# A change to a kernel

A Trainium2 kernel in raw Bass. Each change is traced through the code before it is run; then its result is given, and at the end why.

## The inputs

From the reference program:

~~~python
kernel_name = 'mk_macaron_d1_jaxref_r8_6e67dc'
_drawn_inputs = setup_inputs
def setup_inputs(seed: int=0):
    np.random.seed(seed)
    _w = jnp.asarray
    def _L0_attn_setup():
        import jax, jax.numpy as jnp
        import numpy as np
        import math
        B, S, D_IN, D_KQ, D_OUT = (4, 256, 128, 128, 128)
        key = jax.random.key(seed)
        ks = jax.random.split(key, 7)
        sc = 0.02
        return {'x': jax.random.normal(ks[0], (B, S, D_IN), jnp.float32), 'Wq': jax.random.normal(ks[1], (D_KQ, D_IN), jnp.float32) * sc, 'bq': jax.random.normal(ks[2], (D_KQ,), jnp.float32) * sc, 'Wk': jax.random.normal(ks[3], (D_KQ, D_IN), jnp.float32) * sc, 'bk': jax.random.normal(ks[4], (D_KQ,), jnp.float32) * sc, 'Wv': jax.random.normal(ks[5], (D_OUT, D_IN), jnp.float32) * sc, 'bv': jax.random.normal(ks[6], (D_OUT,), jnp.float32) * sc}
    _L0_attn_in = _L0_attn_setup()
    def _L0_ffn_setup():
        import jax, jax.numpy as jnp
        import numpy as np
        N_HEADS = 4
        key = jax.random.key(seed)
        k1, k2, k3, k4 = jax.random.split(key, 4)
        dmodel, n_experts, expert_size = (128, 64, 128)
        B, S = (4, 256)
        x = jax.random.normal(k1, (B, S, dmodel), dtype=jnp.float32)
        expert_sel = jax.random.normal(k2, (n_experts, dmodel), dtype=jnp.float32) * dmodel ** (-0.5)
        keys = jax.random.normal(k3, (n_experts, dmodel, expert_size), dtype=jnp.float32) * dmodel ** (-0.5)
        values = jax.random.normal(k4, (n_experts, expert_size, dmodel), dtype=jnp.float32) * (n_experts * expert_size) ** (-0.5)
        return {'x': x, 'expert_sel': expert_sel, 'keys': keys, 'values': values}
    _L0_ffn_in = _L0_ffn_setup()
    _d = {'L0_attn_x': _L0_attn_in['x'], 'L0_attn_Wq': _L0_attn_in['Wq'], 'L0_attn_bq': _L0_attn_in['bq'], 'L0_attn_Wk': _L0_attn_in['Wk'], 'L0_attn_bk': _L0_attn_in['bk'], 'L0_attn_Wv': _L0_attn_in['Wv'], 'L0_attn_bv': _L0_attn_in['bv'], 'L0_ffn_expert_sel': _L0_ffn_in['expert_sel'], 'L0_ffn_keys': _L0_ffn_in['keys'], 'L0_ffn_values': _L0_ffn_in['values']}
    _x0 = _d['L0_attn_x']
    _d['L0_attn_x'] = jax.random.normal(jax.random.fold_in(jax.random.key(seed), 1), (4, 1024, 128), dtype=_x0.dtype)
    del _x0
    return _d
def setup_inputs(seed=0):
    import zlib
    import numpy as np
    out = dict(_drawn_inputs(seed))
    spreads = {}
    factors = {'L0_attn_Wq': 8.0, 'L0_attn_bq': 22.081, 'L0_attn_Wk': 8.0, 'L0_attn_bk': 64.0}
    for name, (base, spread) in spreads.items():
        noise = np.random.default_rng([zlib.crc32(name.encode()), seed]).standard_normal(out[name].shape)
        drawn = base * np.exp(spread * noise) if base else spread * noise
        out[name] = jnp.asarray(drawn.astype(out[name].dtype))
    for name, factor in factors.items():
        out[name] = (out[name] * factor).astype(out[name].dtype)
    return out
~~~

## The kernel

This version passes the check below. Parts that the changes do not touch are left out, as marked.

~~~python
import concourse.bass as bass
from concourse import mybir
from contextlib import ExitStack
import math
class SelfSync:
    def __init__(self, eng, sem):
        self.eng, self.sem, self.count, self.loop_part = eng, sem, 0, None
    def did(self, instruction):
        instruction.then_inc(self.sem, 1)
        self.count += 1
    def wait(self):
        self.eng.wait_ge(self.sem, self.count if self.loop_part is None else self.loop_part + self.count)
def moe_attention_macaron_kernel(nc, x, Wq, bq, Wk, bk, Wv, bv, expert_sel, keys, values, out):
    fp32, bf16 = mybir.dt.float32, mybir.dt.bfloat16
    i32, u32 = mybir.dt.int32, mybir.dt.uint32
    ALU, ACT, AX = mybir.AluOpType, mybir.ActivationFunctionType, mybir.AxisListType
    P = 128
    B, S, D = x.shape
    E = keys.shape[0]
    TOP = 4
    NT = B * S // P
    HALVES = 2
    HT = NT // HALVES
    ROUTES = 2 * HALVES
    CH = 4
    RC = HT // CH
    BT = S // P
    BC = BT // CH
    SG = 4
    NG = -(-(HT * TOP + E - 1) // SG)
    SLOTS = NG * SG * P
    UN = 4
    YR = 8
    LAG = UN // 2
    EPS = 1e-5
    SCALE = 1.0 / math.sqrt(D)
    NEVER = -3.0e38
    LOGIT_CAP = 17.5
    ROUTE_BASE = [0, RC, 2 * RC + 2 * BC, 3 * RC + 4 * BC]
    ATT_BASE = [2 * RC, 3 * RC + 2 * BC]
# ... lines 41 to 43 left out
    with ctx:
        def sb(name, shape, dt=fp32):
            return ctx.enter_context(nc.sbuf_tensor(name, shape, dt))
        def pb(name, shape, dt=fp32):
            return ctx.enter_context(nc.psum_tensor(name, shape, dt))
        def sem(name):
            return ctx.enter_context(nc.semaphore(name))
        Xs = [nc.dram_tensor(f"sorted_in_{h}", [SLOTS, D], fp32).ap() for h in range(HALVES)]
        Ys = [nc.dram_tensor(f"sorted_out_{h}", [SLOTS, D], fp32).ap() for h in range(HALVES)]
        Xs_g = [a.rearrange("(g q p) d -> g p q d", q=SG, p=P) for a in Xs]
        Ys_g = [a.rearrange("(g q p) d -> g p q d", q=SG, p=P) for a in Ys]
        res = sb("res", [P, NT, D])
# ... lines 56 to 63 left out
        yg = sb("yg", [P, YR, TOP, D])
# ... lines 65 to 67 left out
        before = sb("before", [P, P], bf16)
# ... lines 69 to 90 left out
        QT = sb("QT", [P, 2, S])
        KT = sb("KT", [P, 2, S])
        V = xin[:, :, :, :].rearrange("p u q d -> p (u q) d").rearrange("p (a b) d -> p a b d", a=2)
        Pm = sb("Pm", [P, 2, S])
        PT = sb("PT", [P, 2, S])
# ... lines 96 to 104 left out
        pair = prod[:, 0:E // 2 * 2 * CH // HT, :].rearrange("p e t -> p (e t)").bitcast(bf16).rearrange("p (j e t) -> p j e t", j=2, e=E)
# ... lines 106 to 114 left out
        gate = sb("gate", [P, NT, TOP])
# ... lines 116 to 125 left out
        bank23 = pb("bank23", [P, 2, 512])
        bank45 = pb("bank45", [P, 2, 512])
        bank67 = pb("bank67", [P, 2, 512])
        def turned_place(r, c):
            if r < HALVES:
                return bank01[:, c % 2, :]
            return bank45[:, 0, :] if c == 2 else bank01[:, 1, :]
        def logits_place(r, c):
            if r < HALVES:
                return bank23[:, c % 2, :]
            return (bank45, bank67)[c % 2][:, 1, :]
# ... lines 137 to 167 left out
        owner_ready = sem("owner_ready")
        rank_mm = sem("rank_mm")
        pos_ready = sem("pos_ready")
# ... lines 171 to 180 left out
        gathered = [sem(f"gathered{s}") for s in range(2)]
        combined = sem("combined")
# ... lines 183 to 191 left out
        dve_self = sem("dve_self")
        out_stored = sem("out_stored")
        block = ctx.enter_context(nc.Block())
        def tile_of(buf, t):
            return buf[:, bass.ds(t, 1), :].rearrange("p o d -> p (o d)")
        def skewed(eng, r, step, lo=-2):
            for g in range(lo, 0):
                step(g, r * NG + g, g)
            if r == 0:
                for g in range(UN):
                    step(g, g, g)
            first_turn = 1 if r == 0 else 0
            with eng.Fori(first_turn, NG // UN - 1) as i:
                for u in range(UN):
                    step(None, i * UN + (r * NG + u), u)
            for g in range(NG - UN, NG):
                step(g, r * NG + g, g)
        @block.sync
        def _(sp):
            for c in range(NT // CH):
                sp.dma_start(res[:, c * CH:(c + 1) * CH, :], x_t[:, c * CH:(c + 1) * CH, :]).then_inc(x_in[c], 16)
            sp.wait_ge(zero_ready, 1)
            rows = P * zero.shape[1] // D
# ... lines 215 to 221 left out
            for r in range(ROUTES):
                h = r % HALVES
                n0 = r * NG
                def load(g, n, s):
                    if not isinstance(n, int) or n >= UN:
                        sp.wait_ge(slots_turned, n - (UN - 1))
                    sp.dma_start(xin[:, s, :, :], Xs_g[h][bass.ds(g, 1)].rearrange("o p q d -> (o p) q d")
                                 if not isinstance(g, int) else Xs_g[h][g]).then_inc(xin_loaded[s], 16)
                def store(g, n, s):
                    sp.wait_ge(y_ready, n + 1)
                    sp.dma_start(Ys_g[h][bass.ds(g, 1)].rearrange("o p q d -> (o p) q d")
                                 if not isinstance(g, int) else Ys_g[h][g],
                                 yout[:, s, :, :]).then_inc(y_stored[s], 16)
                sp.wait_ge(scattered[h], 16 * TOP * HT * (r // HALVES + 1))
                if r >= HALVES:
                    sp.wait_ge(combined, HT * (r - HALVES + 1))
                    sp.wait_ge(z_added, 2 * BT * (NT // HT))
                for g in range(UN + 2):
# ... lines 240 to 249 left out
            for c in range(NT // CH):
                sp.wait_ge(combined, NT + (c + 1) * CH)
                sp.dma_start(out_t[:, c * CH:(c + 1) * CH, :], res[:, c * CH:(c + 1) * CH, :]).then_inc(out_stored, 16)
            sp.wait_ge(out_stored, 16 * (NT // CH))
        @block.gpsimd
        def _(gp):
# ... lines 256 to 263 left out
            for buf, op, fill, step, mult, n in (
# ... lines 265 to 267 left out
                nc.gpsimd.affine_select(out=buf[:, :], in_=buf[:, :], compare_op=op, fill=fill, base=0,
                                        pattern=[[step, n]], channel_multiplier=mult).then_inc(const_ready, 1)
            nc.gpsimd.memset(restart[:, :, 0:1], 0.0).then_inc(const_ready, 1)
            nc.gpsimd.memset(ones_b[:, :], 1.0).then_inc(const_ready, 1)
# ... lines 272 to 275 left out
            def scatter(r):
# ... lines 277 to 281 left out
                for t in range(h * HT, (h + 1) * HT):
                    if t % CH == 0:
                        gp.wait_ge(pos_ready, r * RC + t % HT // CH + 1)
                    for k in range(TOP):
                        nc.gpsimd.indirect_dma_start(
                            out=Xs[h], out_offset=bass.IndirectOffsetOnAxis(ap=pos[:, t, k:k + 1], axis=0),
                            in_=xln[:, t, :], in_offset=None).then_inc(scattered[h], 16)
            def gather(r):
# ... lines 290 to 292 left out
                for t in range(HT):
                    m = r * HT + t
                    if m >= 2:
                        gp.wait_ge(gathered[m % 2], 16 * TOP * (m // 2))
                    if m >= YR:
                        gp.wait_ge(combined, m - YR + 1)
                    for k in range(TOP):
                        nc.gpsimd.indirect_dma_start(
                            out=yg[:, m % YR, k, :], out_offset=None, in_=Ys[h],
                            in_offset=bass.IndirectOffsetOnAxis(ap=pos[:, h * HT + t, k:k + 1], axis=0),
                        ).then_inc(gathered[m % 2], 16)
            for f in range(2):
                scatter(2 * f)
# ... lines 306 to 309 left out
        def _(pe):
            def turn_sel():
                pe.wait_ge(sel_loaded, 16)
                nc.tensor.transpose(bank67[:, 0, 0:E], w_in[0:E, 3, :], ident[0:E, 0:E]).then_inc(sel_turned, 1)
            def turn_weights():
                pe.wait_ge(w_loaded, 16 * 6)
                pe.wait_ge(owner_ready, 1)
                for j in range(3):
                    last = nc.tensor.transpose(bank67[:, 0, j * P:(j + 1) * P], w_in[:, j, :], ident[:, :])
                last.then_inc(w_turned, 1)
            def turn_chunk(idx, to, tile0):
                pe.wait_ge(normed, idx + 1)
                if idx >= 2:
                    pe.wait_ge(nT_ready, idx - 1)
                for q in range(CH):
                    last = nc.tensor.transpose(to[:, q * P:(q + 1) * P], xln[:, tile0 + q, :], ident[:, :])
                last.then_inc(turned, 1)
            def route_turn(r, c):
                turn_chunk(ROUTE_BASE[r] + c, turned_place(r, c), (r % HALVES) * HT + c * CH)
            def route_logits(r, c):
                pe.wait_ge(nT_ready, ROUTE_BASE[r] + c + 1)
                if r * RC + c >= 2:
                    pe.wait_ge(logits_out, r * RC + c - 1)
                to = logits_place(r, c)
                for q in range(CH):
                    last = nc.tensor.matmul(to[:, q * E:(q + 1) * E], nT[:, c % 2, q * P:(q + 1) * P],
                                            wT[:, 3, 0:E], start=True, stop=True)
                last.then_inc(chunk_mm, 1)
            def route(r):
                if r >= HALVES:
                    route_turn(r, RC - 1)
                    route_logits(r, RC - 1)
                else:
                    if r == 0:
                        pe.wait_ge(const_ready, 11)
                    for c in range(RC + 1):
                        if c < RC:
                            route_turn(r, c)
                        if r == 0 and c == 0:
                            turn_sel()
                            pe.wait_ge(sel_ready, 1)
                        if c >= 1:
                            route_logits(r, c - 1)
                if r == 1:
                    pe.wait_ge(w_ready, 1)
                pe.wait_ge(runs_ready, r + 1)
                nc.tensor.matmul(bank67[0:E, 0, 0:1], runs[:, :, HT - 1], ones_b[:, 0:1],
                                 start=True, stop=True).then_inc(cnt_mm, 1)
                eh = E // 2
                for j in range(2):
                    nc.tensor.matmul(bank45[:, j, :], before[:, :], mask[:, j * eh:(j + 1) * eh, :].rearrange("p e t -> p (e t)"),
                                     start=True, stop=False)
                    nc.tensor.matmul(bank45[:, j, :], ones_b[:, :], runs[:, j * eh:(j + 1) * eh, :].rearrange("p e t -> p (e t)"),
                                     start=False, stop=False)
                pe.wait_ge(tiles_ready, r + 1)
                nc.tensor.matmul(bank67[0:E, 0, 0:1], upto[:, :], tiles_b[:, :], start=True, stop=True).then_inc(end_mm, 1)
                pe.wait_ge(start_ready, r + 1)
                nc.tensor.matmul(bank67[0:1, 1, 0:NG * SG], ones_b[0:E, 0:1], past[:, :],
                                 start=True, stop=True).then_inc(owner_mm, 1)
                for j in range(2):
                    last = nc.tensor.matmul(bank45[:, j, :].rearrange("p (e t) -> p e t", t=HT), tile_rows[:, :],
                                            start_d[:, j * eh:(j + 1) * eh].unsqueeze(2).to_broadcast([E, eh, HT]),
                                            start=False, stop=True)
                last.then_inc(rank_mm, 1)
            def experts(r):
                h = r % HALVES
                regs = [pe.alloc_register(f"pe_owner{r}_{q}") for q in range(SG)]
                pe.wait_ge(owner_ready, r + 1)
                pe.wait_ge(pos_ready, (r + 1) * RC)
                if r == 0:
                    pe.wait_ge(vals_loaded, 16)
                def turn(n, s, u):
                    pe.wait_ge(xin_loaded[u], u_count(n, u))
                    if not isinstance(n, int) or n >= 2:
                        pe.wait_ge(sxT_ready, n - 1)
                    for q in range(SG):
                        last = nc.tensor.transpose(bank01[:, s, q * P:(q + 1) * P], xin[:, u, q, :], ident[:, :])
                    last.then_inc(slots_turned, 1)
                def u_count(n, u):
                    return (n - u) * (16 // UN) + 16 if not isinstance(n, int) else 16 * (n // UN + 1)
                def first(n, s, u):
                    pe.wait_ge(sxT_ready, n + 1)
                    pe.wait_ge(keys_staged, n + 1)
                    if not isinstance(n, int) or n >= 2:
                        pe.wait_ge(h_ready, n - 1)
                    for q in range(SG):
                        last = nc.tensor.matmul(bank23[:, s, q * P:(q + 1) * P], wk[:, u, q, :],
                                                sxT[:, s, q * P:(q + 1) * P], start=True, stop=True)
                    last.then_inc(h_mm, 1)
                def second(n, s, g):
                    pe.load(regs, owner[0:1, h, bass.ds(g * SG, SG)])
                    pe.wait_ge(h_ready, n + 1)
                    if not isinstance(n, int) or n >= 2:
                        pe.wait_ge(y_ready, n - 1)
                    for q in range(SG):
                        e = pe.snap(regs[q], min_val=0, max_val=E - 1)
                        last = nc.tensor.matmul(bank45[:, s, q * D:(q + 1) * D], hT[:, s, q * P:(q + 1) * P],
                                                vals_sb[:, bass.ds(e, 1), :].rearrange("p o d -> p (o d)"),
                                                start=True, stop=True)
                    last.then_inc(y_mm, 1)
                def step(g, n, u):
                    if g is None or g + 2 < NG:
                        turn(n + 2, u % 2, (u + 2) % UN)
                    if g is None or (g >= -1 and g + 1 < NG):
                        first(n + 1, (u + 1) % 2, (u + 1) % UN)
                    if g is None or g >= 0:
                        second(n, u % 2, n - r * NG)
                skewed(pe, r, step)
            def attend(pair):
                base = ATT_BASE[pair]
                place = ((bank45[:, 0, :], bank45[:, 1, :], bank67[:, 0, :]),
                         (bank67[:, 1, :], bank23[:, 0, :], bank23[:, 1, :]))
                def project(c):
                    n = 2 * BC * pair + c
                    pe.wait_ge(nT_ready, base + c + 1)
                    if c >= 2:
                        pe.wait_ge(q_ready, n - 1)
                        pe.wait_ge(k_ready, n - 1)
                        pe.wait_ge(v_ready, n - 1)
                    to_q, to_k, to_v = place[c % 2]
                    nc.tensor.matmul(to_q, wT[:, 0, :], nT[:, c % 2, :], start=True, stop=True).then_inc(q_mm, 1)
                    nc.tensor.matmul(to_k, wT[:, 1, :], nT[:, c % 2, :], start=True, stop=True).then_inc(k_mm, 1)
                    for q in range(CH):
                        last = nc.tensor.matmul(to_v[:, q * D:(q + 1) * D], nT[:, c % 2, q * P:(q + 1) * P],
                                                wT[:, 2, :], start=True, stop=True)
                    last.then_inc(chunk_mm, 1)
# ... lines 436 to 441 left out
                def scores(j):
                    z, row, i = pair * 2 * BT + j, j // BT, j % BT
                    if j == 0:
                        pe.wait_ge(q_ready, 2 * BC * (pair + 1))
                        pe.wait_ge(k_ready, 2 * BC * (pair + 1))
                        pe.wait_ge(v_ready, 2 * BC * (pair + 1))
                    if j >= 2:
                        pe.wait_ge(exp_ready, z - 1)
# ... lines 450 to 459 left out
                def turn_probs(j):
                    z, i = pair * 2 * BT + j, j % BT
                    pe.wait_ge(exp_ready, z + 1)
                    if z >= 1:
                        pe.wait_ge(pT_ready, z)
                    for n in range(i + 1):
                        last = nc.tensor.transpose(bank01[:, n // 4, (n % 4) * P:(n % 4 + 1) * P],
                                                   Pm[:, j % 2, n * P:(n + 1) * P], ident[:, :])
                    last.then_inc(p_turned, 1)
                def weigh(j):
                    z, row, i = pair * 2 * BT + j, j // BT, j % BT
                    pe.wait_ge(pT_ready, z + 1)
                    if z >= 2:
                        pe.wait_ge(z_added, z - 1)
                    for n in range(i + 1):
                        last = nc.tensor.matmul(bank23[:, j % 2, 0:D], PT[:, j % 2, n * P:(n + 1) * P], V[:, row, n, :],
                                                start=(n == 0), stop=(n == i))
                    last.then_inc(z_mm, 1)
# ... lines 478 to 481 left out
                for j in range(2 * BT):
                    if j in (BT + 2, BT + 3):
                        pe.wait_ge(logits_out, r * RC + j - BT - 1)
                    if j + 2 < 2 * BT:
                        scores(j + 2)
# ... lines 487 to 492 left out
                    weigh(j)
                    if j == BT:
                        route_turn(r, 0)
                    if j == BT + 1:
                        route_logits(r, 0)
                        route_turn(r, 1)
                    if j == 2 * BT - 2:
                        route_turn(r, 2)
                route_logits(r, 2)
            route(0)
            turn_weights()
            route(1)
            experts(0)
            experts(1)
# ... lines 507 to 513 left out
        def _(act):
# ... lines 515 to 522 left out
            def sel_out():
                act.wait_ge(sel_turned, 1)
                nc.scalar.copy(wT[:, 3, 0:E], bank67[:, 0, 0:E]).then_inc(sel_ready, 1)
            def weights_out():
                act.wait_ge(w_loaded, 16 * 6)
                nc.scalar.mul(bq_s[:, :], bq_c[:, :], SCALE)
                act.wait_ge(w_turned, 1)
                nc.scalar.copy(wT[:, 0:3, :], bank67[:, 0, 0:3 * P].rearrange("p (j n) -> p j n", j=3)).then_inc(w_ready, 1)
            def inverse_spread(idx, c):
                act.wait_ge(stats_ready, idx + 1)
                nc.scalar.activation(lnv[:, c, :], var[:, c, :], ACT.Ln, bias=eps_c[:, 0:1]).then_inc(ln_ready, 1)
                act.wait_ge(ln_ready, idx + 1)
                nc.scalar.activation(rstd[:, c, :], lnv[:, c, :], ACT.Exp, scale=-0.5).then_inc(rstd_ready, 1)
            def normalise(idx, c, tile0):
                act.wait_ge(shift_ready, idx + 1)
                for q in range(CH):
                    last = nc.scalar.activation(xln[:, tile0 + q, :], res[:, tile0 + q, :], ACT.Identity,
                                                bias=shift[:, c, q:q + 1], scale=rstd[:, c, q:q + 1])
                last.then_inc(normed, 1)
            def copy_turned(idx, c, place):
                act.wait_ge(turned, idx + 1)
                if idx >= 2:
                    act.wait_ge(chunk_mm, idx - 1)
                nc.scalar.copy(nT[:, c, :], place).then_inc(nT_ready, 1)
            def norm_steps(base, chunks, tile0, after=None, once=None):
                for c in range(chunks + 2):
                    if c < chunks:
                        inverse_spread(base + c, c % 2)
                    if 0 <= c - 1 < chunks:
                        normalise(base + c - 1, (c - 1) % 2, tile0 + (c - 1) * CH)
                    if c == 1 and once is not None:
                        once()
                    if 0 <= c - 2:
                        copy_turned(base + c - 2, (c - 2) % 2, bank01[:, (c - 2) % 2, :])
                        if after is not None:
                            after(c - 2)
            def route_part(r, c, part):
                idx = ROUTE_BASE[r] + c
                if part == 0:
                    inverse_spread(idx, c % 2)
                elif part == 1:
                    normalise(idx, c % 2, (r % HALVES) * HT + c * CH)
                else:
                    copy_turned(idx, c % 2, turned_place(r, c))
            def route(r):
                h = r % HALVES
                if r < HALVES:
                    norm_steps(ROUTE_BASE[r], RC, h * HT, once=sel_out if r == 0 else None)
                else:
                    route_part(r, RC - 1, 0)
                    route_part(r, RC - 1, 1)
                    route_part(r, RC - 1, 2)
                act.wait_ge(top_ready, (r + 1) * RC)
                if r >= 1:
                    act.wait_ge(gates_ready, r)
                nc.scalar.activation(ge[:, :, :], top[:, :, 0:TOP], ACT.Exp, scale=-1.0).then_inc(gate_exp, 1)
            def experts(r):
                def step(g, n, u):
                    if g is None or g + 2 < NG:
                        m = n + 2
                        act.wait_ge(slots_turned, m + 1)
                        if not isinstance(m, int) or m >= 2:
                            act.wait_ge(h_mm, m - 1)
                        nc.scalar.copy(sxT[:, u % 2, :], bank01[:, u % 2, :]).then_inc(sxT_ready, 1)
                    if g is None or (g >= -1 and g + 1 < NG):
                        m = n + 1
                        act.wait_ge(h_mm, m + 1)
                        if not isinstance(m, int) or m >= 2:
                            act.wait_ge(y_mm, m - 1)
                        nc.scalar.activation(hT[:, (u + 1) % 2, :], bank23[:, (u + 1) % 2, :], ACT.Relu).then_inc(h_ready, 1)
                    if g is None or g >= 0:
                        act.wait_ge(y_mm, n + 1)
                        if not isinstance(n, int):
                            act.wait_ge(y_stored[u % 2], n * 8 - 8 * (u % 2))
                        elif n >= 2:
                            act.wait_ge(y_stored[u % 2], 16 * (n // 2))
                        nc.scalar.copy(yout[:, u % 2, :, :].rearrange("p q d -> p (q d)"), bank45[:, u % 2, :]).then_inc(y_ready, 1)
                skewed(act, r, step)
            def attend(pair):
                score_bank = (bank45, bank67)
                place = ((bank45[:, 0, :], bank45[:, 1, :]), (bank67[:, 1, :], bank23[:, 0, :]))
                def project_out(c):
                    n = 2 * BC * pair + c
                    row, half = c // BC, c % BC
                    to_q, to_k = place[c % 2]
                    act.wait_ge(q_mm, n + 1)
                    nc.scalar.activation(QT[:, row, half * 512:(half + 1) * 512], to_q, ACT.Identity,
                                         bias=bq_s[:, 0:1], scale=SCALE).then_inc(q_ready, 1)
                    act.wait_ge(k_mm, n + 1)
                    nc.scalar.activation(KT[:, row, half * 512:(half + 1) * 512], to_k, ACT.Identity,
                                         bias=bk_c[:, 0:1]).then_inc(k_ready, 1)
                act.wait_ge(scattered[pair], 16 * TOP * HT)
                norm_steps(ATT_BASE[pair], 2 * BC, pair * HT, lambda c: project_out(c - 1) if c else None)
                project_out(2 * BC - 1)
                def exps(j):
                    z, i = pair * 2 * BT + j, j % BT
                    act.wait_ge(max_ready, z + 1)
                    if z >= 2:
                        act.wait_ge(p_turned, z - 1)
                    if z >= 4:
                        act.wait_ge(z_added, z - 3)
                    w = (i + 1) * P
                    nc.scalar.activation(Pm[:, j % 2, 0:w], score_bank[j % 2][:, :, :].rearrange("p a n -> p (a n)")[:, 0:w],
                                         ACT.Exp, bias=nmax[:, j % 2, :], accum_out=rowsum[:, j % 4, :]).then_inc(exp_ready, 1)
                def probs_out(j):
                    z, i = pair * 2 * BT + j, j % BT
                    act.wait_ge(p_turned, z + 1)
                    if z >= 2:
                        act.wait_ge(z_mm, z - 1)
                    if z == 0:
                        act.wait_ge(filled[HALVES - 1], 16 * (SLOTS * D // (P * zero.shape[1])))
                    w = (i + 1) * P
                    nc.scalar.copy(PT[:, j % 2, 0:w], bank01[:, :, :].rearrange("p a n -> p (a n)")[:, 0:w]).then_inc(pT_ready, 1)
                along = {BT - 3: ((0, 0),), BT - 2: ((0, 1),), BT - 1: ((1, 0),), BT: ((0, 2), (1, 1)),
                         BT + 1: ((1, 2),), BT + 4: ((2, 0),), BT + 5: ((2, 1),), 2 * BT - 2: ((2, 2),)}
                exps(0)
                exps(1)
                probs_out(0)
                for j in range(2 * BT):
                    if j + 1 < 2 * BT:
                        probs_out(j + 1)
                    if j + 2 < 2 * BT:
                        exps(j + 2)
                    for c, part in along.get(j, ()):
                        route_part(HALVES + pair, c, part)
# ... lines 648 to 659 left out
        def _(dve):
            me = SelfSync(dve, dve_self)
            nc.vector.memset(zero, 0.0).then_inc(zero_ready, 1)
            def spread(idx, c, tile0):
                for q in range(CH):
                    me.did(nc.vector.bn_stats(stats[:, c, q, :], res[:, tile0 + q, :]))
                me.wait()
                even, odd = stats[:, c, :, 1], stats[:, c, :, 4]
                me.did(nc.vector.tensor_tensor(msum[:, c, :], even, odd, ALU.add))
                me.did(nc.vector.tensor_tensor(mdif[:, c, :], even, odd, ALU.subtract))
                me.did(nc.vector.tensor_tensor(dev2[:, c, :], stats[:, c, :, 2], stats[:, c, :, 5], ALU.add))
                me.wait()
                me.did(nc.vector.tensor_scalar(mean[:, c, :], msum[:, c, :], -0.5, None, ALU.mult))
                me.did(nc.vector.scalar_tensor_tensor(mdif2[:, c, :], mdif[:, c, :], 0.25, mdif[:, c, :], ALU.mult, ALU.mult))
                me.wait()
                nc.vector.scalar_tensor_tensor(var[:, c, :], dev2[:, c, :], 1.0 / D, mdif2[:, c, :],
                                               ALU.mult, ALU.add).then_inc(stats_ready, 1)
            def shifts(idx, c):
                dve.wait_ge(rstd_ready, idx + 1)
                nc.vector.tensor_tensor(shift[:, c, :], mean[:, c, :], rstd[:, c, :], ALU.mult).then_inc(shift_ready, 1)
            def take(r, c):
                dve.wait_ge(chunk_mm, ROUTE_BASE[r] + c + 1)
                nc.vector.tensor_scalar(lg[:, c * CH:(c + 1) * CH, :], logits_place(r, c)[:, 0:CH * E].rearrange("p (q e) -> p q e", e=E),
                                        LOGIT_CAP, -100.0, ALU.min, ALU.max).then_inc(logits_out, 1)
            def pick(r, c):
                dve.wait_ge(logits_out, r * RC + c + 1)
                for t in range(c * CH, (c + 1) * CH):
                    last = nc.vector.max(top[:, t, :], lg[:, t, :])
                last.then_inc(top_ready, 1)
                dve.wait_ge(top_ready, r * RC + c + 1)
                for t in range(c * CH, (c + 1) * CH):
                    me.did(nc.vector.max_index(topi[:, t, :], top[:, t, :], lg[:, t, :]))
            def mark(c):
                ts = slice(c * CH, (c + 1) * CH)
                me.wait()
                me.did(nc.vector.tensor_copy(topb[:, :, :], topi[:, ts, 0:TOP].rearrange("p t k -> p k t")))
                me.wait()
                me.did(nc.vector.tensor_tensor(hot[:, :, :, :], iota_e[:, :, ts].unsqueeze(1).to_broadcast([P, TOP, E, CH]),
                                               topb[:, :, :].unsqueeze(2).to_broadcast([P, TOP, E, CH]), ALU.is_equal))
                me.wait()
                me.did(nc.vector.tensor_tensor(pair, hot[:, 0:2, :, :], hot[:, 2:4, :, :], ALU.add))
                me.wait()
                me.did(nc.vector.tensor_tensor(mask[:, :, ts], pair[:, 0, :, :], pair[:, 1, :, :], ALU.add))
            def route(r):
                h = r % HALVES
                if r < HALVES:
                    for s in range(RC + 4):
                        if s < RC:
                            dve.wait_ge(x_in[h * RC + s], 16)
                            spread(ROUTE_BASE[r] + s, s % 2, h * HT + s * CH)
                        if 0 <= s - 1 < RC:
                            shifts(ROUTE_BASE[r] + s - 1, (s - 1) % 2)
# ... lines 712 to 731 left out
                nc.vector.tensor_tensor_scan(runs[:, :, :].rearrange("p e t -> p (e t)"), restart[:, :, :].rearrange("p e t -> p (e t)"),
                                             mask[:, :, :].rearrange("p e t -> p (e t)"), 0.0,
                                             ALU.mult, ALU.add).then_inc(runs_ready, 1)
                dve.wait_ge(cnt_mm, r + 1)
                me.did(nc.vector.tensor_scalar(cnt_i[:, :], bank67[0:E, 0, 0:1], float(P - 1), None, ALU.add))
                me.wait()
                me.did(nc.vector.tensor_scalar(cnt_s[:, :], cnt_i[:, :], P.bit_length() - 1, None, ALU.arith_shift_right))
                me.wait()
                nc.vector.tensor_copy(tiles_b[:, :], cnt_s[:, :]).then_inc(tiles_ready, 1)
                dve.wait_ge(tiles_ready, r + 1)
                dve.wait_ge(end_mm, r + 1)
                me.did(nc.vector.tensor_copy(end_c[:, :], bank67[0:E, 0, 0:1]))
                me.wait()
                me.did(nc.vector.tensor_tensor(start_c[:, :], end_c[:, :], tiles_b[:, :], ALU.subtract))
                me.did(nc.vector.tensor_scalar(past[:, :], iota_j[:, :], end_c[:, 0:1], None, ALU.is_ge))
                me.wait()
                nc.vector.tensor_scalar(start_d[:, :], ident[0:E, 0:E], start_c[:, 0:1], None, ALU.mult).then_inc(start_ready, 1)
                dve.wait_ge(owner_mm, r + 1)
                nc.vector.tensor_scalar(owner[0:1, h, :], bank67[0:1, 1, 0:NG * SG], float(E - 1), None, ALU.min).then_inc(owner_ready, 1)
                dve.wait_ge(rank_mm, r + 1)
                for c in range(RC):
# ... lines 753 to 755 left out
                    me.wait()
                    for t in range(c * CH, (c + 1) * CH):
                        me.did(nc.vector.max(slot[:, t, :], prod[:, :, t]))
                    me.wait()
                    nc.vector.tensor_scalar(pos[:, h * HT + c * CH:h * HT + (c + 1) * CH, :], slot[:, ts, 0:TOP], 1.0, None,
                                            ALU.subtract).then_inc(pos_ready, 1)
                dve.wait_ge(gate_exp, r + 1)
                me.did(nc.vector.tensor_scalar(ge[:, :, :], ge[:, :, :], 1.0, 2.0, ALU.add, ALU.mult))
                full = [P, HT, TOP, TOP]
                me.did(nc.vector.tensor_tensor(above[:, :, :, :], topi[:, :, 0:TOP].unsqueeze(2).to_broadcast(full),
                                               topi[:, :, 0:TOP].unsqueeze(3).to_broadcast(full), ALU.is_gt))
                me.wait()
                me.did(nc.vector.reciprocal(gk[:, :, :], ge[:, :, :]))
# ... lines 769 to 775 left out
                me.wait()
                nc.vector.tensor_reduce(gate[:, h * HT:(h + 1) * HT, :], gsel[:, :, :, :], AX.X, ALU.add).then_inc(gates_ready, 1)
                dve.wait_ge(gates_ready, r + 1)
            def combine(m, tile, s, ring=None):
                if isinstance(m, int):
                    dve.wait_ge(gathered[s], 16 * TOP * (m // 2 + 1))
                    rows = yg[:, m % YR, :, :]
                else:
                    dve.wait_ge(gathered[s], m * (16 * TOP // 2) + (2 - s) * (16 * TOP // 2))
                    rows = yg[:, bass.ds(ring, 1), :, :].rearrange("p o k d -> p (o k) d")
                for k in range(TOP):
                    ins = nc.vector.scalar_tensor_tensor(
                        tile_of(res, tile), rows[:, k, :], gate[:, bass.ds(tile, 1), k:k + 1].rearrange("p o d -> p (o d)"),
                        tile_of(res, tile), ALU.mult, ALU.add)
                    if k < TOP - 1:
                        me.did(ins)
                        me.wait()
                    else:
                        ins.then_inc(combined, 1)
            def experts(r):
                h = r % HALVES
                regs = [dve.alloc_register(f"dve_owner{r}_{q}") for q in range(2 * SG)]
                dve.wait_ge(owner_ready, r + 1)
                if r == 0:
                    dve.wait_ge(keys_loaded, 16)
                def stage(n, s, g):
                    if s % 2 == 0:
                        dve.load(regs, owner[0:1, h, bass.ds(g * SG, 2 * SG)])
                    if not isinstance(n, int) or n >= UN:
                        dve.wait_ge(h_mm, n - (UN - 1))
                    for q in range(SG):
                        e = dve.snap(regs[s % 2 * SG + q], min_val=0, max_val=E - 1)
                        last = nc.vector.tensor_copy(wk[:, s, q, :], keys_sb[:, bass.ds(e, 1), :].rearrange("p o d -> p (o d)"))
                    last.then_inc(keys_staged, 1)
                def step(g, n, u):
                    if g is None or g + 2 < NG:
                        stage(n + 2, (u + 2) % UN, n - r * NG + 2)
                    if h == 1 and u % 2 == 1 and (g is None or g >= 0):
                        tile_after(g, n, u)
                def tile_after(g, n, u):
                    if g is None:
                        t = loop_turn[0] * (UN // 2) + (u // 2 - LAG)
                        combine(t + (r - 1) * HT, t, (u // 2 - LAG) % 2, t % YR)
                    elif g // 2 >= LAG:
                        t = g // 2 - LAG
                        combine((r - 1) * HT + t, t, t % 2)
                loop_turn = [None]
                first_turn = 1 if r == 0 or h == 1 else 0
                for g in range(-2, first_turn * UN):
                    step(g, r * NG + g, g)
                turns = NG // UN - 1 - first_turn
                per_turn = (UN // 2) * (TOP - 1) if h == 1 else 0
                n_before = me.count
                with dve.Fori(first_turn, first_turn + turns) as i:
                    loop_turn[0] = i
                    me.loop_part = i * per_turn - first_turn * per_turn if per_turn else None
                    for u in range(UN):
                        step(None, i * UN + (r * NG + u), u)
                me.loop_part = None
                assert me.count - n_before == per_turn
                me.count += per_turn * (turns - 1)
                for g in range(NG - UN, NG):
                    step(g, r * NG + g, g)
                if h == 1:
                    for t in range(HT - LAG, HT):
                        combine((r - 1) * HT + t, t, t % 2)
            def attend(pair, between):
                dve.wait_ge(combined, (pair + 1) * HT)
                place_v = (bank67[:, 0, :], bank23[:, 1, :])
                def values_out(c):
                    n = 2 * BC * pair + c
                    dve.wait_ge(chunk_mm, ATT_BASE[pair] + c + 1)
                    nc.vector.tensor_tensor(V[:, c // BC, (c % BC) * CH:(c % BC + 1) * CH, :],
                                            place_v[c % 2].rearrange("p (q d) -> p q d", d=D),
                                            bv_r[:, :].unsqueeze(1).to_broadcast([P, CH, D]), ALU.add).then_inc(v_ready, 1)
                for c in range(2 * BC + 2):
                    if c < 2 * BC:
                        spread(ATT_BASE[pair] + c, c % 2, pair * HT + c * CH)
                    if 0 <= c - 1 < 2 * BC:
                        shifts(ATT_BASE[pair] + c - 1, (c - 1) % 2)
                between(-2)
                for c in range(2 * BC):
                    values_out(c)
                between(-1)
                def largest(j):
                    dve.wait_ge(s_mm, pair * 2 * BT + j + 1)
                    src = (bank45, bank67)[j % 2][:, :, :].rearrange("p a n -> p (a n)")
                    nc.vector.tensor_reduce(nmax[:, j % 2, :], src[:, 0:(j % BT + 1) * P], AX.X, ALU.max,
                                            negate=True).then_inc(max_ready, 1)
                r = HALVES + pair
                def alongside(j):
                    def spread_chunk(c):
                        dve.wait_ge(z_added, (pair * RC + c + 1) * CH)
                        spread(ROUTE_BASE[r] + c, c % 2, pair * HT + c * CH)
                    if j == BT - 4:
# ... lines 871 to 877 left out
                    elif j == BT + 1:
                        take(r, 0)
                    elif j == BT + 2:
                        take(r, 1)
                        pick(r, 0)
                    elif j == BT + 3:
                        spread_chunk(2)
                        mark(0)
                    elif j == BT + 4:
                        shifts(ROUTE_BASE[r] + 2, 0)
                        pick(r, 1)
                    elif j == BT + 5:
                        mark(1)
                largest(0)
                largest(1)
                for j in range(2 * BT):
                    z = pair * 2 * BT + j
                    if j + 2 < 2 * BT:
                        largest(j + 2)
# ... lines 897 to 901 left out
                    nc.vector.scalar_tensor_tensor(res[:, z, :], bank23[:, j % 2, 0:D], rinv[:, j % 2, :], res[:, z, :],
                                                   ALU.mult, ALU.add).then_inc(z_added, 1)
                    between(j)
                    alongside(j)
                dve.wait_ge(z_added, 2 * BT * (pair + 1))
            done = [0]
            def combine_next(upto_n):
                while done[0] < min(upto_n, HT):
                    m = HT + done[0]
                    combine(m, m, m % 2)
                    done[0] += 1
            route(0)
            route(1)
            experts(0)
            experts(1)
            attend(0, lambda j: combine_next(2 * j + 5 if j < 0 else 3 + (j + 1) * 3 // 4))
            route(2)
            combine_next(HT)
            attend(1, lambda j: None)
            route(3)
            experts(2)
            experts(3)
            for t in range(HT):
                combine(3 * HT + t, HT + t, t % 2)
_INS = ['L0_attn_x', 'L0_attn_Wq', 'L0_attn_bq', 'L0_attn_Wk', 'L0_attn_bk', 'L0_attn_Wv', 'L0_attn_bv',
        'L0_ffn_expert_sel', 'L0_ffn_keys', 'L0_ffn_values']
def kernel(**inputs):
    import numpy as _np
# ... lines 930 to 934 left out
    for name in _INS:
        a = _np.ascontiguousarray(inputs[name])
        arrays[f"in_{name}_dram"] = a
        args.append(nc.dram_tensor(f"in_{name}_dram", a.shape, _mybir.dt.from_np(a.dtype), kind="ExternalInput").ap())
    shape = inputs['L0_attn_x'].shape
    out = nc.dram_tensor("out_0_dram", shape, _mybir.dt.float32, kind="ExternalOutput").ap()
# ... lines 941 to 944 left out
~~~

## The check

Each version is built for the chip and then run in the instruction-level simulator with its race detector on. The run must end, and the outputs must be finite and agree with the reference within bounds. A version can fail by a data race, a semaphore race, a deadlock, NaN or inf, wrong values, a read of memory that it has not written, or a refusal by the build. The simulator fills memory that was never written with NaN and refuses most reads of bytes that still belong to an earlier tile.

## Change 1, to the kernel above

~~~diff
--- before.py
+++ after.py
@@ -417,11 +417,15 @@
                 skewed(pe, r, step)
             def attend(pair):
                 base = ATT_BASE[pair]
-                place = ((bank45[:, 0, :], bank45[:, 1, :], bank67[:, 0, :]),
-                         (bank67[:, 1, :], bank23[:, 0, :], bank23[:, 1, :]))
+                place = ((bank67[:, 1, :], bank23[:, 0, :], bank23[:, 1, :]),
+                         (bank45[:, 0, :], bank45[:, 1, :], bank67[:, 0, :]))
                 def project(c):
                     n = 2 * BC * pair + c
                     pe.wait_ge(nT_ready, base + c + 1)
+                    if c == 0:
+                        pe.wait_ge(owner_ready, HALVES + pair)
+                    if c == 1:
+                        pe.wait_ge(pos_ready, (HALVES + pair) * RC)
                     if c >= 2:
                         pe.wait_ge(q_ready, n - 1)
                         pe.wait_ge(k_ready, n - 1)
@@ -496,8 +500,7 @@
                     if j == BT + 1:
                         route_logits(r, 0)
                         route_turn(r, 1)
-                    if j == 2 * BT - 2:
-                        route_turn(r, 2)
+                route_turn(r, 2)
                 route_logits(r, 2)
             route(0)
             turn_weights()
@@ -569,6 +572,7 @@
                 if r < HALVES:
                     norm_steps(ROUTE_BASE[r], RC, h * HT, once=sel_out if r == 0 else None)
                 else:
+                    route_part(r, RC - 2, 2)
                     route_part(r, RC - 1, 0)
                     route_part(r, RC - 1, 1)
                     route_part(r, RC - 1, 2)
@@ -600,7 +604,7 @@
                 skewed(act, r, step)
             def attend(pair):
                 score_bank = (bank45, bank67)
-                place = ((bank45[:, 0, :], bank45[:, 1, :]), (bank67[:, 1, :], bank23[:, 0, :]))
+                place = ((bank67[:, 1, :], bank23[:, 0, :]), (bank45[:, 0, :], bank45[:, 1, :]))
                 def project_out(c):
                     n = 2 * BC * pair + c
                     row, half = c // BC, c % BC
@@ -634,7 +638,7 @@
                     w = (i + 1) * P
                     nc.scalar.copy(PT[:, j % 2, 0:w], bank01[:, :, :].rearrange("p a n -> p (a n)")[:, 0:w]).then_inc(pT_ready, 1)
                 along = {BT - 3: ((0, 0),), BT - 2: ((0, 1),), BT - 1: ((1, 0),), BT: ((0, 2), (1, 1)),
-                         BT + 1: ((1, 2),), BT + 4: ((2, 0),), BT + 5: ((2, 1),), 2 * BT - 2: ((2, 2),)}
+                         BT + 1: ((1, 2),), BT + 4: ((2, 0),), 2 * BT - 2: ((2, 1),)}
                 exps(0)
                 exps(1)
                 probs_out(0)
@@ -700,6 +704,9 @@
                 me.did(nc.vector.tensor_tensor(pair, hot[:, 0:2, :, :], hot[:, 2:4, :, :], ALU.add))
                 me.wait()
                 me.did(nc.vector.tensor_tensor(mask[:, :, ts], pair[:, 0, :, :], pair[:, 1, :, :], ALU.add))
+            def attend_spread(pair, c):
+                dve.wait_ge(combined, pair * HT + (c + 1) * CH)
+                spread(ATT_BASE[pair] + c, c % 2, pair * HT + c * CH)
             def route(r):
                 h = r % HALVES
                 if r < HALVES:
@@ -738,6 +745,8 @@
                 me.did(nc.vector.tensor_scalar(cnt_s[:, :], cnt_i[:, :], P.bit_length() - 1, None, ALU.arith_shift_right))
                 me.wait()
                 nc.vector.tensor_copy(tiles_b[:, :], cnt_s[:, :]).then_inc(tiles_ready, 1)
+                if r == HALVES:
+                    attend_spread(1, 0)
                 dve.wait_ge(tiles_ready, r + 1)
                 dve.wait_ge(end_mm, r + 1)
                 me.did(nc.vector.tensor_copy(end_c[:, :], bank67[0:E, 0, 0:1]))
@@ -759,6 +768,11 @@
                     me.wait()
                     nc.vector.tensor_scalar(pos[:, h * HT + c * CH:h * HT + (c + 1) * CH, :], slot[:, ts, 0:TOP], 1.0, None,
                                             ALU.subtract).then_inc(pos_ready, 1)
+                    if r == HALVES and c == 0:
+                        shifts(ATT_BASE[1], 0)
+                        attend_spread(1, 1)
+            def gates(r):
+                h = r % HALVES
                 dve.wait_ge(gate_exp, r + 1)
                 me.did(nc.vector.tensor_scalar(ge[:, :, :], ge[:, :, :], 1.0, 2.0, ALU.add, ALU.mult))
                 full = [P, HT, TOP, TOP]
@@ -792,6 +806,19 @@
                         me.wait()
                     else:
                         ins.then_inc(combined, 1)
+            def combine_two(m):
+                for u in (m, m + 1):
+                    dve.wait_ge(gathered[u % 2], 16 * TOP * (u // 2 + 1))
+                for k in range(TOP):
+                    for u in (m, m + 1):
+                        if k:
+                            dve.wait_ge(dve_self, me.count - 1)
+                        ins = nc.vector.scalar_tensor_tensor(res[:, u, :], yg[:, u % YR, k, :], gate[:, u, k:k + 1],
+                                                             res[:, u, :], ALU.mult, ALU.add)
+                        if k < TOP - 1:
+                            me.did(ins)
+                        else:
+                            ins.then_inc(combined, 1)
             def experts(r):
                 h = r % HALVES
                 regs = [dve.alloc_register(f"dve_owner{r}_{q}") for q in range(2 * SG)]
@@ -839,23 +866,24 @@
                 if h == 1:
                     for t in range(HT - LAG, HT):
                         combine((r - 1) * HT + t, t, t % 2)
-            def attend(pair, between):
-                dve.wait_ge(combined, (pair + 1) * HT)
-                place_v = (bank67[:, 0, :], bank23[:, 1, :])
+            def attend(pair, between, before_chunk):
+                place_v = (bank23[:, 1, :], bank67[:, 0, :])
                 def values_out(c):
                     n = 2 * BC * pair + c
                     dve.wait_ge(chunk_mm, ATT_BASE[pair] + c + 1)
                     nc.vector.tensor_tensor(V[:, c // BC, (c % BC) * CH:(c % BC + 1) * CH, :],
                                             place_v[c % 2].rearrange("p (q d) -> p q d", d=D),
                                             bv_r[:, :].unsqueeze(1).to_broadcast([P, CH, D]), ALU.add).then_inc(v_ready, 1)
-                for c in range(2 * BC + 2):
+                for c in range(2 * pair, 2 * BC + 1):
                     if c < 2 * BC:
-                        spread(ATT_BASE[pair] + c, c % 2, pair * HT + c * CH)
-                    if 0 <= c - 1 < 2 * BC:
+                        before_chunk(c)
+                        attend_spread(pair, c)
+                    if c > 0:
                         shifts(ATT_BASE[pair] + c - 1, (c - 1) % 2)
+                    if c > 1:
+                        values_out(c - 2)
                 between(-2)
-                for c in range(2 * BC):
-                    values_out(c)
+                values_out(2 * BC - 1)
                 between(-1)
                 def largest(j):
                     dve.wait_ge(s_mm, pair * 2 * BT + j + 1)
@@ -882,11 +910,12 @@
                         pick(r, 0)
                     elif j == BT + 3:
                         spread_chunk(2)
-                        mark(0)
                     elif j == BT + 4:
                         shifts(ROUTE_BASE[r] + 2, 0)
                         pick(r, 1)
                     elif j == BT + 5:
+                        mark(0)
+                    elif j == BT + 6:
                         mark(1)
                 largest(0)
                 largest(1)
@@ -906,20 +935,21 @@
                 dve.wait_ge(z_added, 2 * BT * (pair + 1))
             done = [0]
             def combine_next(upto_n):
-                while done[0] < min(upto_n, HT):
-                    m = HT + done[0]
-                    combine(m, m, m % 2)
-                    done[0] += 1
+                while done[0] + 2 <= min(upto_n, HT):
+                    combine_two(HT + done[0])
+                    done[0] += 2
             route(0)
+            gates(0)
             route(1)
+            gates(1)
             experts(0)
             experts(1)
-            attend(0, lambda j: combine_next(2 * j + 5 if j < 0 else 3 + (j + 1) * 3 // 4))
+            attend(0, lambda j: combine_next(2 * j + 6 if j < 0 else min(4 + (j + 2) // 2, YR)), lambda c: None)
             route(2)
-            combine_next(HT)
-            attend(1, lambda j: None)
+            attend(1, lambda j: gates(2) if j == -1 else None, lambda c: combine_next((c + 1) * CH))
             route(3)
             experts(2)
+            gates(3)
             experts(3)
             for t in range(HT):
                 combine(3 * HT + t, HT + t, t % 2)
~~~

### Trace

1. Hunks in order.
- PE `attend`: `place` swaps its two entries. `project(0)` gains a wait on `owner_ready`, `project(1)` one on `pos_ready`.
- PE: `route_turn(r, 2)` moves behind the j loop.
- ACT `route`: `route_part(r, RC - 2, 2)` is added. `along` loses (2,2) and moves (2,1) to j = 14. ACT `place` swaps.
- DVE: `attend_spread` is new. `route(2)` calls it for chunks 0 and 1 of pair 1, with one `shifts`. `gates(r)` is split from `route(r)`.
- DVE: `combine_two` is new, touching `res`, `yg`, `gate`, `gathered`, `dve_self`, `combined`.
- DVE `attend`: the wait on `combined` goes, `place_v` swaps, the loop starts at `2 * pair`, and `values_out` interleaves.
- DVE: `mark(0)` and `mark(1)` move to j = 13 and 14. `combine_next` works in pairs, and the driver order changes.

2. Constants: NT = 32, HT = 16, RC = 4, BT = 8, BC = 2, NG = 32, YR = 8, ROUTE_BASE = [0, 4, 12, 20], ATT_BASE = [8, 16].

3. Do the three engines agree on banks? PE c = 0 writes q, k, v to bank67[1], bank23[0], bank23[1]; c = 1 to bank45[0], bank45[1], bank67[0]. ACT reads (67[1], 23[0]) and (45[0], 45[1]); DVE `place_v` is (23[1], 67[0]). They agree.

4. Does `project(0)` of pair 1 overwrite something `route(2)` still reads? DVE reads bank67[1] in the instruction that raises `owner_ready` to 3, and `pe.wait_ge(owner_ready, HALVES + pair)` asks for 3. DVE reads bank67[0] for `end_c` earlier in order. Bank45 is read for the ranks before `pos_ready` reaches 12, and `project(1)` waits for 12. Bank23's last readers are the z updates, which DVE awaited through `z_added` before `route(2)`. All closed.

5. PE and ACT around chunk 2 (idx 14). After the loop PE waits `normed` 15, turns into bank45[0] and increments `turned` to 15. The score readers of bank45 are past, since `turn_probs(14)` waited `exp_ready` and exp waited `max_ready`. `route_logits(r, 2)` needs `nT_ready` 15; ACT supplies it first in `route(r)`, needing `turned` 15 and `chunk_mm` 13. ACT reaches j = 14 without needing PE's moved turn. No cycle shows in these lines.

6. Statistic indices. `attend_spread(1, 0)` produces idx 16 after idx 15. It waits `combined` 16 + 4 = 20; `attend_spread(1, 1)` waits 24. In `attend(0)` the targets are 2, 4, then `min(4 + (j + 2) // 2, 8)`: j = 0 gives 5 (no pair fits), j = 2 gives 6, j = 6 gives 8. Thus `combined` is 16 + 8 = 24 and both waits can be met. Chunks 2 and 3 call `combine_next(12)` and `combine_next(16)`, giving 28 and 32. The removed wait on `combined` is replaced chunk by chunk.

7. Could `shifts(16)` inside `route(2)` hang? It needs `rstd_ready` 17. ACT gets there after `top_ready` 12 and `gates_ready` 2, both already produced. In `attend(1)` trip c = 2, DVE does spread 18, shifts 17, then `values_out(0)` on `chunk_mm` 17. ACT needs exactly stats 19 and shift 18 before `copy_turned(16)`, so PE can project. Trip 3 repeats this one higher, and trip 4 once more without a spread. The unprinted PE lines between `project` and `scores` limit how far this can be followed.

8. Gather ring: m = 31 waits `combined` 24, which step 6 reaches in `attend(0)`. `combine_two(m)` waits both parities at 64 * (m // 2 + 1), and gather m + 2 is not issued before that count. No slot or counting conflict appears.

9. `gates` moves. `gates(2)` runs before pair 1's `pick` rewrites `topi`; `ge` is rewritten only after `gates_ready` 3. `gates(3)` comes before the final combines that read half 1's `gate`. Any aliasing of its scratch lies in left-out lines. `mark(0)` and `mark(1)` still follow `pick(r, 1)`, and `me.wait()` covers it.

10. `combine_two` by hand, with me.count = C at entry and tiles m and m+1.
- k = 0: both instructions count, to C+1 and C+2.
- k = 1: tile m waits C+1 and becomes C+3; tile m+1 waits C+2 and becomes C+4.
- k = 2: tile m waits C+3 and becomes C+5; tile m+1 waits C+4 and becomes C+6.
- k = 3, tile m: me.count is C+6, so it waits C+5, its own k = 2 result. It takes `ins.then_inc(combined, 1)`, so me.count stays C+6.
- k = 3, tile m+1: does `me.count - 1` name its predecessor? It evaluates to C+5 again, while the k = 2 write of `res[:, m + 1, :]` is increment C+6.
The wait is one short.

11. Does anything else order that pair? Between the k = 2 write of tile m+1 and its k = 3 read stands only tile m's k = 3 instruction, whose wait is also C+5 and whose `combined` increment nobody awaits here. The two `gathered` waits come before k = 0. So DVE reads `res[:, m + 1, :]` with no semaphore covering its write, and writes it again.

12. Is DVE order enough? The Trainium skill's VectorE page says the drain does not make a same-engine read-after-write safe, and that such a pair needs a semaphore. It also reports that one intervening DVE op removed the stale read in measurement, so silicon values might survive. That is an observed timing effect and not an order a race detector can credit. The older `combine` follows every counted step with `me.wait()`, and every dependent DVE pair in the printed code has a wait.

13. When is it met? The first call is `combine_two(16)` at `between(-2)` of `attend(0)`, on tile 17, and each of the eight calls repeats it. The order is missing on every schedule. Earlier phases changed only by having `gates` called right after `route`. Bank swaps, chunk statistics and PE/ACT order close. The forecast is a data race on `res` inside DVE, with stale finite values as the fallback symptom.

Verdict before the run: it fails with a data race (chance of passing: 7 in 100).

### Result

The version failed with a data race.

~~~text
RaceCondition: Single-core race (core 0)
READ(res) without proper synchronization with prior op WRITE(res) which is DVE instruction #649, but this READ is only synchronized with DVE instructions through #648.
Prior Instruction I-7966 : DVE TensorScalarPtr wait:S[dve_self]>=287 out=[dt.float32@res_set+2176:[[4096, 128], [1, 128]]] in=[dt.float32@yg_set+768:[[4096, 128], [1, 128]], dt.float32@gate_set+70:[[128, 128], [1, 1]], dt.float32@res_set+2176:[[4096, 128], [1, 128]]] op0=AluOpType.mult reverse0=False op1=AluOpType.add reverse1=False apply_transpose=False is_tensor_scalar_addr=False is_scalar_tensor_tensor=True is_tensor_tensor_scan=False negate_second_output=False  update:S[dve_self]++1
Current Instruction I-7970 : DVE TensorScalarPtr wait:S[dve_self]>=288 out=[dt.float32@res_set+2176:[[4096, 128], [1, 128]]] in=[dt.float32@yg_set+896:[[4096, 128], [1, 128]], dt.float32@gate_set+71:[[128, 128], [1, 1]], dt.float32@res_set+2176:[[4096, 128], [1, 128]]] op0=AluOpType.mult reverse0=False op1=AluOpType.add reverse1=False apply_transpose=False is_tensor_scalar_addr=False is_scalar_tensor_tensor=True is_tensor_tensor_scan=False negate_second_output=False  update:S[combined]++1
~~~

## Trying a fix

Step 10 found it. DVE I-7970 is the k = 3 read of `res` at 2176 = 17 * 128, tile 17; it waits 288, while I-7966, its k = 2 write, waits 287 and raises `dve_self` to 289. Only this last wait needs `me.count` without the subtraction.

~~~diff
--- before.py
+++ after.py
@@ -813,5 +813,5 @@
                     for u in (m, m + 1):
                         if k:
-                            dve.wait_ge(dve_self, me.count - 1)
+                            dve.wait_ge(dve_self, me.count - (1 if k < TOP - 1 or u == m else 0))
                         ins = nc.vector.scalar_tensor_tensor(res[:, u, :], yg[:, u % YR, k, :], gate[:, u, k:k + 1],
                                                              res[:, u, :], ALU.mult, ALU.add)
~~~

The last instruction of each pair now waits C+6, the increment of its own k = 2 write; every other wait already names its predecessor. No increment or count changes, and C+6 is issued earlier on DVE, so the wait can be met. The risk is a second fault behind the first, likely in scratch aliasing around the moved `gates` or in left-out PE lines. The printed bank, statistic and gather orders favour a pass. Chance of passing: 82 in 100.

The patched version passed the check.

The run confirms that the check raises no race or other failure once tile m+1's last wait takes in its own k = 2 write. The patch cures the fault and adds no order beyond that pair: the interleaving of the two tiles and the rest of the change stay. The aliasing risk in the forecast was a guess at left-out lines; the simulator reported none, and the patched version was not run on a chip.

## Why change 1 failed

The rule comes from the checker's message and from the Trainium skill's VectorE page: with no explicit drain between the two, a DVE read must be covered by a semaphore count that includes the DVE write of the same bytes. Before the change, `combine` called `me.wait()` after each counted step, with no other tile's step in between, so the next read waited for its own predecessor.

On a chip, the Trainium skill's VectorE page reports that one intervening DVE op removed the stale read, and tile m's k = 3 instruction intervenes here. Harm is thus unlikely, though this pattern was not measured. The same page rules out relying on the DRAIN alone.

The trace in hindsight. The forecast was right, and step 10 decided it; step 13 named the call and the tile at which the race was then reported. Step 9 has one slip, the word "still": before the change `mark(0)` ran at j = BT + 3, ahead of `pick(r, 1)` at j = BT + 4, and only the new order puts it behind; its conclusion about the new code holds. The patched version shows that the bank swaps, chunk statistics, moved turns and split `gates` pass this check together. Step 7 stopped at unprinted PE lines, step 9 at unprinted aliasing and step 8 partly at unprinted gather lines; the pass settles these for the simulator only. Step 12's doubt about stale values on silicon stays open: not run.

To carry over. When two dependent chains are interleaved on one engine and waits are written relative to a running count, evaluate the wait in the last round, where an instruction that increments another semaphore stops the count from advancing.
